# A change to a kernel

A Trainium2 kernel in raw Bass. Each change is traced through the code before it is run; then its result is given, and at the end why.

## The inputs

The reference program's inputs, by name, type and shape:

~~~text
x: float32 [32, 64, 1024]
itok_B_0_15: int32 [32]
L0_cond_weights: float32 [16, 64, 64]
L0_ffn_w: float32 [1024, 1024]
L0_ffn_b: float32 [1024]
L1_cond_weights: float32 [16, 64, 64]
L1_ffn_q_weight: int32 [1024, 1024]
L1_ffn_q_scale: float32 [16384]
L1_ffn_bias: float32 [1024]
L1_ffn_lora_A: float32 [8, 1024]
L1_ffn_lora_B: float32 [1024, 8]
~~~

## The kernel

This version passes the check below. Parts that the changes do not touch are left out, as marked.

~~~python
from contextlib import ExitStack
import numpy as np
import concourse.bass as bass
from concourse import mybir
F32 = mybir.dt.float32
F32R = mybir.dt.float32r
I32 = mybir.dt.int32
ALU = mybir.AluOpType
ACT = mybir.ActivationFunctionType
P = 128
BANK = 512
THRESHOLD = 0.05
LORA_SCALING = 32.0 / 8.0
NF4_LEVELS = [-1.0, -0.6961928009986877, -0.5250730514526367, -0.39491748809814453,
              -0.28444138169288635, -0.18477343022823334, -0.09105003625154495, 0.0,
              0.07958029955625534, 0.16093020141124725, 0.24611230194568634, 0.33791524171829224,
              0.44070982933044434, 0.5626170039176941, 0.7229568362236023, 1.0]
NF4_ZERO = 7
def line_through(a, level_a, b, level_b):
    f = np.float32
    want = (f(level_a), f(level_b))
    def near(v):
        up = down = f(v)
        yield up
        for _ in range(200):
            up, down = np.nextafter(up, f(9)), np.nextafter(down, f(-9))
            yield up
            yield down
# ... lines 29 to 33 left out
def nf4_lines():
    f = np.float32
    lv = [f(x) for x in NF4_LEVELS]
    z = NF4_ZERO
    def first_line(a, b):
        want = abs(lv[a]), abs(lv[b])
        middle = (float(want[1]) - float(want[0])) / (b - a)
        for i in range(-8, 9):
            slope = f(middle + i * float(np.spacing(f(abs(middle)))))
            offset = f(-a * float(slope))
            add = f(float(want[0]) - (a * float(slope) + float(offset)))
            if all(f(f(q * float(slope) + float(offset)) + add) == w for q, w in zip((a, b), want)):
                return (float(slope), float(offset)), float(add)
        raise ValueError("no such line")
    sides = []
    for way in (1, -1):
        line, add = first_line(z + way, z + 2 * way)
        lines = [line]
        for k in (3, 5, 7):
            a, b = z + way * k, z + way * (k + 1)
            lines.append(line_through(a, abs(lv[a]), b, abs(lv[b])) if b >= 0 else (-0.5, 1.0))
        sides.append((lines, add))
    for q in range(16):
        value = []
        for lines, add in sides:
            first, *others = (f(q * float(f(s)) + float(f(o))) for s, o in lines)
            value.append(max(f(first + f(add)), *others, f(0)))
        assert value[0] - value[1] == lv[q], q
    return sides
def build(nc, x, itok, mix0, w0, b0, mix1, q_weight, q_scale, b1, lora_a, lora_b, out):
    B, C, T = x.shape
    NCOND = mix0.shape[0]
    G = q_scale.shape[0] * 64 // T // T * (T // 64)
    R = lora_a.shape[0]
    NT = B * C // P
    KB = T // P
    NH = T // BANK
    HB = KB // NH
    ND = KB * NH
    GH = G // NH
    NL = 4
    NC = NL - 1
    LR = 2
    SP = 3
    QS = 3
    NM = 4
    LAST = 2 * NT - 1
    F = 4
    XS = 4
    WARM = 10
    SB = NT + 4
    NP = (2 * NT - SB) // 2
    assert C * 2 == P and NH == 2 and ND == NT and G == 16 and R == 8
    sides = nf4_lines()
    x_v = x.rearrange("(t s) c f -> t (s c) f", s=2)
    out_v = out.rearrange("(t s) c f -> t (s c) f", s=2)
    w0_v = w0.rearrange("(k p) o -> k p o", p=P)
    q_v = q_weight.rearrange("(h o p) (k i) -> h k p o i", h=NH, p=P, i=P)
    scale_v = q_scale.rearrange("(o p g) -> p o g", p=P, g=G)
    lora_b_v = lora_b.rearrange("(o p) r -> p o r", p=P)
    BOTH = (2, 4, 6)
    SIGNED = tuple(k for k in range(KB) if k not in BOTH)
    ABS = (0, 1, 3, 2, 5, 4, 7, 6)
    B11, B21, B22, B12, T1, T2, T3, T4 = range(8)
    PIECES = [(j + HB * (r // 2), (0, 1, 1, 0)[r]) for j in range(HB) for r in range(4)]
    BLOCK = (B11, B12, B22, B21)
    A12, A11, S1, S2, S3, S4, A22 = range(7)
    PRODUCTS = ((A12, B21, 0), (A11, B11, 1), (S1, T1, 2), (S2, T2, 3), (S3, T3, 0), (S4, B22, 1),
                (A22, T4, 2))
    NPR = len(PRODUCTS)
    U, V = range(2)
    TAKES = ((0, 0, 0), (1, 0, 0), (3, U, None), (2, V, None), (4, 1, 0), (4, 1, 1), (5, 0, 1), (6, 1, 0))
    NTK = len(TAKES)
    SUMS = ((U, 1, 0), (V, 1, 1), (V, 0, 1))
    W_ORDER = (T1, T2, B11, B21, B22, T3, B12)
    NTS = 12
    COMPLETE = ((T1, 3), (T3, 5), (T2, 6), (T4, 10))
    def share(total, m):
        m = min(m, NH * NT - 3)
        whole = 3 * NH * F + 10 * (NH * (NT - F) - 3)
        return total * (3 * min(m, NH * F) + 10 * max(0, m - NH * F)) // whole
    def sums_by(m):
        return NTS * HB * (m - NH * NT) // (NH * (SB - NT))
    def ready_in(d):
        return next(m for m in range(NH * NT) if share(2 * NC * ND, m + 1) >= 2 * NC * (d + 1))
    def turned_in(d):
        return max(NH * F, ready_in(d) + 2)
    def bank_of(q):
        if q >= NH * NT:
            return q % F
        return q % F if q < 2 * F else (q - 2 * F) % 3
    def had_bank(q):
        return max((p for p in range(q) if bank_of(p) == bank_of(q)), default=-1)
    with ExitStack() as ctx:
        def sb(name, shape, dt, until=ctx):
            return until.enter_context(nc.sbuf_tensor(name, shape, dt))
        def ps(name, shape):
            return ctx.enter_context(nc.psum_tensor(name, shape, F32))
        def sem(name):
            return ctx.enter_context(nc.semaphore(name))
        tok = sb("tok", [1, B], I32)
        b_raw = sb("b_raw", [P, KB, R], F32)
        X = sb("X", [P, XS, T], F32)
        hh = sb("hh", [P, 2, KB, P], F32R)
        hl = sb("hl", [P, 2, KB, P], F32R)
        ys = sb("ys", [P, F, BANK], F32)
        col_scale = sb("col_scale", [P, T], F32)
        bias = sb("bias", [P, T], F32)
        bias1 = sb("bias1", [P, T], F32)
        mix = sb("mix", [P, NM, P], F32)
        loraA = sb("loraA", [P, T], F32R)
        loraB = sb("loraB", [P, T], F32R)
        scales = sb("scales", [P, KB, G], F32)
        ident = sb("ident", [P, P], F32)
        ones = sb("ones", [P, P], F32)
        q_raw = sb("q_raw", [P, QS, HB, P], I32)
        side_p = sb("side_p", [P, SP, BANK], F32)
        side_n = sb("side_n", [P, BANK], F32)
        with ExitStack() as first_use:
            T0 = sb("T0", [P, NH, KB, BANK], F32R, first_use)
        W_T4 = sb("W_T4", [P, 2, HB, BANK], F32R)
        side_S1 = sb("side_S1", [P, 2, BANK], F32R)
        plain_sums = sb("plain_sums", [P, NH * KB - 2 * HB - 2, BANK], F32)
        with ExitStack() as first_use:
            x_first = sb("x_first", [P, F, T], F32, first_use)
        W01 = sb("W01", [P, NPR, 2, HB // 2, BANK], F32R)
        with ExitStack() as first_use:
            w_in = sb("w_in", [P, KB, T], F32, first_use)
            h23 = sb("h23", [P, 2, 2, KB, P], F32R, first_use)
            a_in = sb("a_in", [P, T], F32, first_use)
            b_wide = sb("b_wide", [P, KB, P], F32, first_use)
        W23 = sb("W23", [P, NPR, 2, HB // 2, BANK], F32R)
        def w1(part, c, j):
            if c == T4:
                return W_T4[:, part, j, :]
            return (W01, W23)[j // 2][:, W_ORDER.index(c), part, j % 2, :]
        def w_raw(k, n):
            return w_in[:, k, n * BANK:(n + 1) * BANK]
        a_raw = a_in[:, :]
        def high(g):
            if g in (2, 3):
                return h23[:, 0, g - 2, :, :]
            return hh[:, g % 2, :, :]
        def low(g):
            if g in (2, 3):
                return h23[:, 1, g - 2, :, :]
            return hl[:, g % 2, :, :]
        def x_of(g):
            if g < F:
                return x_first[:, g, :]
            return X[:, g % XS, :]
        def half(g, n):
            return x_of(g)[:, n * BANK:(n + 1) * BANK]
        def side(o, part):
            places = {A12: (0, 0), A11: (0, 1), S2: (1, 0), S3: (1, 1)}
            if o in places:
                buf, h = places[o]
                return (hh, hl)[part][:, buf, h * HB:(h + 1) * HB, :]
            if o == S1:
                at = side_S1[:, part, :]
            else:
                at = w1(part, B12, {S4: 0, A22: 2}[o])
            return at.rearrange("p (b c) -> p b c", b=HB)
        def plain(i):
            return plain_sums[:, i, :]
        xT = ps("xT", [P, NH, HB, P])
# ... lines 200 to 202 left out
        wT_flat = acc[:, 3, :]
        def turned(g, h):
            if g in (1, 3):
                return acc[:, 2 + h, :].rearrange("p (b c) -> p b c", b=HB)
            if g >= SB and g % 2:
                return spare[:, h, :].rearrange("p (b c) -> p b c", b=HB)
            return xT[:, h, :, :]
        def turned_flat(g, h):
            return turned(g, h).rearrange("p b c -> p (b c)")
        def flat(h):
            return xT[:, h, :, :].rearrange("p b c -> p (b c)")
# ... lines 214 to 216 left out
        s_spill = [sem(f"s_spill{t}") for t in range(F)]
# ... lines 218 to 229 left out
        s_xT = sem("s_xT")
        s_hh = sem("s_hh")
        s_hl = sem("s_hl")
        s_acc = sem("s_acc")
        s_ys = sem("s_ys")
        s_xb = sem("s_xb")
# ... lines 236 to 245 left out
        s_abs = sem("s_abs")
        s_sign = sem("s_sign")
        s_neg = sem("s_neg")
        s_T0 = sem("s_T0")
# ... lines 250 to 256 left out
        s_loraB = sem("s_loraB")
        s_line = sem("s_line")
        s_max = sem("s_max")
        s_lev = sem("s_lev")
        s_wn = sem("s_wn")
        s_wT = sem("s_wT")
        s_Wh = sem("s_Wh")
        s_Wl = sem("s_Wl")
        s_res1 = sem("s_res1")
        s_T = sem("s_T")
        s_Th = sem("s_Th")
        def need(eng, s, v):
            if v > 0:
                eng.wait_ge(s, v)
        def bank_free(eng, q):
            left = had_bank(q)
            if left >= NH * NT:
                eng.wait_ge(s_res1, left - NH * NT + 1)
            elif left >= 0:
                eng.wait_ge(s_ys, left + 1)
        def tile_done(eng, t):
            eng.wait_ge(s_res0, F + t + 1 if t < F else NH * (t + 1))
        def t_plain(c):
            return plain({T1: 1, T3: 3, T2: 4, T4: 5}[c])
        def sum_of(i):
            return ys[:, i, :]
        def arrived(eng, g):
            if g < F:
                eng.wait_ge(s_x0[g], 16)
            else:
                eng.wait_ge(s_xin[g % XS], 16 * (g // XS))
        def left_count(g):
            return 16 * (g // XS + (1 if g >= SB + 2 * (NP - 1) else 0))
        def taken(p, a):
            return NTK * p + a + 1
        def load_condition(eng, g, s):
            table = mix1 if g >= NT else mix0
            c = eng.value_load(tok[0:1, 2 * (g % NT) + s:2 * (g % NT) + s + 1],
                               min_val=0, max_val=NCOND - 1)
            eng.dma_start(mix[s * C:(s + 1) * C, g % NM, s * C:(s + 1) * C],
                          table[bass.ds(c, 1)].rearrange("a c d -> c (a d)")
                          ).then_inc(s_mix[g % NM], 16)
        def load_weights(eng, k, n):
            eng.dma_start(w_raw(k, n), w0_v[k][:, n * BANK:(n + 1) * BANK]).then_inc(s_win[n * KB + k], 16)
        def last_of(tile, n=None):
            return max(a for a in range(NTK) if TAKES[a][1] == tile and TAKES[a][2] is not None
                       and n in (None, TAKES[a][2]))
        block = ctx.enter_context(nc.Block())
        @block.sync
        def _(sp):
            def load_x(g):
                if g < F:
                    sp.dma_start(x_of(g), x_v[g]).then_inc(s_x0[g], 16)
                    return
                if g // XS > 1:
                    sp.wait_ge(s_left[g % XS], left_count(g - XS))
                src = out_v[g - NT] if g >= NT else x_v[g]
                sp.dma_start(x_of(g), src).then_inc(s_xin[g % XS], 16)
            def load_mix(g):
                need(sp, s_xT, NH * (g - NM + 1))
                for s in range(2):
                    load_condition(sp, g, s)
            def load_q(d):
                k, n = PIECES[d]
                need(sp, s_line, 2 * NL * (d - QS + 1))
                sp.dma_start(q_raw[:, d % QS, :, :], q_v[n, k]).then_inc(s_qin[d % QS], 16)
            def spill(t):
                tile_done(sp, t)
                sp.dma_start(out_v[t], x_of(t)).then_inc(s_spill[t] if t < F else s_left[t % XS], 16)
            def store_one(g):
                sp.wait_ge(s_res1, NH * (g - NT + 1))
                sp.dma_start(out_v[g - NT], x_of(g)).then_inc(s_left[g % XS], 16)
            def store(p, tile):
                g = SB + 2 * p + tile
                sp.wait_ge(s_take, taken(p, last_of(tile)))
                sp.dma_start(out_v[g - NT], x_of(g)).then_inc(s_left[g % XS], 16)
            def store_half(p, tile, n):
                g = SB + 2 * p + tile
                sp.wait_ge(s_take, taken(p, last_of(tile, n)))
                sp.dma_start(out_v[g - NT][:, n * BANK:(n + 1) * BANK], half(g, n)
                             ).then_inc(s_left[g % XS], 16)
# ... lines 338 to 409 left out
            for t in range(F):
                sp.wait_ge(s_spill[t], 16)
            for k in range(XS):
                g = max(g for g in range(F, LAST + 1) if g % XS == k)
                sp.wait_ge(s_left[k], left_count(g))
        @block.gpsimd
        def _(pool):
            def add_bias(g):
                arrived(pool, g)
                pool.wait_ge(s_b1 if g >= NT else s_b0, 16)
                pool.wait_ge(s_xT, NH * (g + 1))
                pool.tensor_tensor(x_of(g), x_of(g), (bias1 if g >= NT else bias)[:, :], ALU.add
                                   ).then_inc(s_xb, 1)
            def result_half(q):
                t, n = q % F, q // F
                pool.wait_ge(s_xb, t + 1)
                pool.wait_ge(s_ys, q + 1)
                pool.tensor_tensor(half(t, n), half(t, n), ys[:, t, :], ALU.add).then_inc(s_res0, 1)
            def result(g):
                pool.wait_ge(s_xb, g + 1)
                pool.wait_ge(s_ys, NH * (g + 1))
                at = NH * g % F
                pool.tensor_tensor(x_of(g), x_of(g),
                                   ys[:, at:at + NH, :].rearrange("p a f -> p (a f)"), ALU.add
                                   ).then_inc(s_res0, NH)
            def sums(n, start, stop):
                cols = slice(n * BANK, (n + 1) * BANK)
                for j in range(start, stop):
                    pool.wait_ge(s_abs, n * KB + j + 1)
                    if j == 1:
                        pool.tensor_tensor(col_scale[:, cols], w_raw(ABS[0], n), w_raw(ABS[1], n),
                                           ALU.add).then_inc(s_sum, 1)
                    else:
                        pool.wait_ge(s_sum, n * (KB - 1) + j - 1)
                        pool.tensor_tensor(col_scale[:, cols], col_scale[:, cols],
                                           w_raw(ABS[j], n), ALU.add).then_inc(s_sum, 1)
            def weight(d):
                k, n = PIECES[d]
                lev = side_p[:, d % SP, :]
                pool.wait_ge(s_max, 2 * NC * (d + 1))
                pool.tensor_tensor(lev, lev, side_n[:, :], ALU.subtract).then_inc(s_lev, 1)
                pool.wait_ge(s_lev, d + 1)
                sc = scales[:, n * HB:(n + 1) * HB, 2 * k:2 * k + 2].unsqueeze(3).to_broadcast(
                    [P, HB, 2, P // 2])
                lev4 = lev.rearrange("p (o g i) -> p o g i", o=HB, g=2)
                pool.tensor_tensor(lev4, lev4, sc, ALU.mult).then_inc(s_wn, 1)
            def weights_of(m):
                for d in range(ND):
                    if ready_in(d) == m:
                        weight(d)
            def low_side(p, i):
                o = (S1, S2, S3, S4)[i - 1]
                pool.wait_ge(s_sideh, NPR * p + o + 1)
                pool.tensor_tensor(side(o, 1).rearrange("p b c -> p (b c)"), plain(i),
                                   side(o, 0).rearrange("p b c -> p (b c)").bitcast(F32), ALU.subtract
                                   ).then_inc(s_Sl, 1)
            def add_sum(p, i):
                which, tile, n = SUMS[i]
                pool.wait_ge(s_xb, SB + 2 * p + tile + 1)
                pool.wait_ge(s_take, taken(p, 2 + which))
                t = half(SB + 2 * p + tile, n)
                pool.tensor_tensor(t, t, sum_of(which), ALU.add).then_inc(s_sum2, 1)
            pool.memset(ident[:, :], 0.0).then_inc(s_zero, 1)
            pool.wait_ge(s_zero, 1)
# ... lines 474 to 519 left out
        def _(act):
            def high_x(g, h):
                act.wait_ge(s_xT, NH * g + h + 1)
                if g >= F and h == 0:
                    act.wait_ge(s_acc, F + g - 3 if g < F + 2 else NH * (g - 1))
                act.activation(high(g)[:, h * HB:(h + 1) * HB, :], turned(g, h), ACT.Copy
                               ).then_inc(s_hh, 1)
            def signs(n, k):
                i = n * KB + k
                act.wait_ge(s_win[i], 16)
                need(act, s_T0, i - 1)
                act.activation(spare[:, i % 2, :], w_raw(k, n), ACT.Sign).then_inc(s_sign, 1)
                act.wait_ge(s_sign, n * len(SIGNED) + SIGNED.index(k) + 1)
            def absolute(n, k):
                if k in BOTH:
                    act.wait_ge(s_T0, n * KB + k + 1)
                act.activation(w_raw(k, n), w_raw(k, n), ACT.Abs).then_inc(s_abs, 1)
            def colscale(n):
                act.wait_ge(s_colsum, n + 1)
                act.activation(col_scale[:, n * BANK:(n + 1) * BANK], flat(n), ACT.Copy,
                               scale=1.0 / T).then_inc(s_colscale, 1)
            def lines(start, stop):
                for u in range(start, stop):
                    d, number = divmod(u, 2 * NL)
                    sign, j = divmod(number, NL)
                    slope, offset = sides[sign][0][j]
                    if number == 0:
                        act.wait_ge(s_qin[d % QS], 16 * (d // QS + 1))
                    if j == 0 and sign == 0:
                        need(act, s_wT, d - SP + 1)
                        dst = side_p[:, d % SP, :]
                    elif j == 0:
                        need(act, s_lev, d)
                        dst = side_n[:, :]
                    else:
                        c = NC * sign + j - 1
                        need(act, s_max, 2 * NC * d + c - LR + 1)
                        if d == 0:
                            act.wait_ge(s_T0, NH * KB)
                        dst = spare[:, c % LR, :]
                    act.activation(dst, q_raw[:, d % QS, :, :].rearrange("p o i -> p (o i)"), ACT.Copy,
                                   scale=slope, bias=offset).then_inc(s_line, 1)
            def high_w(d):
                act.wait_ge(s_wT, d + 1)
                if d == 0:
                    act.wait_ge(s_acc, NH * F)
                act.activation(w1(0, BLOCK[d % 4], d // 4), wT_flat, ACT.Copy).then_inc(s_Wh, 1)
            def high_sums(start, stop):
                for u in range(start, stop):
                    j, step = divmod(u, NTS)
                    for c, at in COMPLETE:
                        if step + 1 == at:
                            act.wait_ge(s_T, u + 1)
                            if u + 1 == COMPLETE[0][1]:
                                for t in range(F):
                                    act.wait_ge(s_spill[t], 16)
                            act.activation(w1(0, c, j), t_plain(c), ACT.Copy).then_inc(s_Th, 1)
            def high_A(p, o, h):
                g = SB + 2 * p + (o == A22)
                act.wait_ge(s_xT, NH * g + h + 1)
                if p == 0:
                    act.wait_ge(s_acc, NH * SB if o == A22 else NH * (SB - 1))
                else:
                    act.wait_ge(s_prod, NPR * (p - 1) + o + 1)
                act.activation(side(o, 0), turned(g, h), ACT.Copy).then_inc(s_sideh, 1)
            def copy_A21(p):
                act.wait_ge(s_xT, NH * (SB + 2 * p + 1) + 1)
                if p == 0:
                    act.wait_ge(s_T, NTS * HB)
                else:
                    act.wait_ge(s_S, 4 * p)
                act.activation(plain(0), turned_flat(SB + 2 * p + 1, 0), ACT.Copy).then_inc(s_c21, 1)
            def high_S(p, i):
                o = (S1, S2, S3, S4)[i - 1]
                act.wait_ge(s_S, 4 * p + i)
                if p == 0:
                    act.wait_ge(s_acc, NH * SB)
                else:
                    act.wait_ge(s_prod, NPR * (p - 1) + o + 1)
                act.activation(side(o, 0).rearrange("p b c -> p (b c)"), plain(i), ACT.Copy
                               ).then_inc(s_sideh, 1)
            def copy_product(p):
                act.wait_ge(s_prod, NPR * p + 2)
                if p == 0:
                    act.wait_ge(s_res0, NH * NT)
                else:
                    act.wait_ge(s_take, taken(p - 1, 2))
                act.activation(sum_of(2), acc[:, PRODUCTS[1][2], :], ACT.Copy).then_inc(s_p1, 1)
            def left_A(p):
                high_A(p, A12, 1)
                high_A(p, A11, 0)
            def left_S(p):
                copy_A21(p)
                for i in range(1, 5):
                    high_S(p, i)
                high_A(p, A22, 1)
# ... lines 616 to 651 left out
            colscale(0)
            signs(1, 5)
            absolute(1, 5)
            absolute(1, 4)
            signs(1, 7)
            absolute(1, 7)
            absolute(1, 6)
            act.wait_ge(s_ain, 64)
            act.activation(loraA[:, :], a_raw, ACT.Copy).then_inc(s_ah, 1)
            per = 2 * NL * ND
            for g in range(SB):
                if g == 1:
                    colscale(1)
                if g == 2:
                    for h in range(NH):
                        act.wait_ge(s_bT, h + 1)
                        act.activation(loraB[:, h * BANK:(h + 1) * BANK], flat(h), ACT.Copy
                                       ).then_inc(s_loraB, 1)
                for m in (NH * g, NH * g + 1):
                    for d in range(ND):
                        if turned_in(d) == m - 1:
                            high_w(d)
                    if F <= g < SB - 1 and m % NH == 0:
                        high_x(g + 1, 0)
                        high_x(g + 1, 1)
                    elif m == NH * SB - 2:
                        left_A(0)
                    if g < NT:
                        lines(share(per, m), share(per, m + 1))
                    else:
                        high_sums(sums_by(m), sums_by(m + 1))
                    if m == NH * F - 2:
                        high_x(F, 0)
                        high_x(F, 1)
            left_S(0)
            for p in range(NP):
                copy_product(p)
                if p + 1 < NP:
                    left_A(p + 1)
                    left_S(p + 1)
        @block.vector
        def _(dve):
            def low_x(g, h):
                dve.wait_ge(s_hh, NH * g + h + 1)
                blocks = slice(h * HB, (h + 1) * HB)
                dve.tensor_tensor(low(g)[:, blocks, :], turned(g, h),
                                  high(g)[:, blocks, :].bitcast(F32), ALU.subtract
                                  ).then_inc(s_hl, 1)
            def ternary(n, k):
                i = n * KB + k
                if k in SIGNED:
                    dve.wait_ge(s_abs, n * KB + ABS.index(k) + 1)
                else:
                    dve.wait_ge(s_win[i], 16)
                    need(dve, s_T0, i - 1)
                    dve.tensor_scalar(spare[:, i % 2, :], w_raw(k, n), -THRESHOLD, None, ALU.is_le
                                      ).then_inc(s_neg, 1)
                    dve.wait_ge(s_neg, n * len(BOTH) + BOTH.index(k) + 1)
                dve.scalar_tensor_tensor(T0[:, n, k, :], w_raw(k, n), THRESHOLD, spare[:, i % 2, :],
                                         ALU.is_ge, ALU.mult if k in SIGNED else ALU.subtract
                                         ).then_inc(s_T0, 1)
            def leave_y(q):
                n = q // F if q < 2 * F else q % NH
                dve.wait_ge(s_acc, q + 1)
                if q >= NH * NT:
                    g = q // NH
# ... lines 718 to 723 left out
                dve.tensor_tensor(ys[:, q % F, :], acc[:, bank_of(q), :],
                                  col_scale[:, n * BANK:(n + 1) * BANK], ALU.mult).then_inc(s_ys, 1)
            def maxima(start, stop):
                for v in range(start, stop):
                    d, c = divmod(v, 2 * NC)
                    sign, j = divmod(c, NC)
                    dst = side_n[:, :] if sign else side_p[:, d % SP, :]
                    dve.wait_ge(s_line, 2 * NL * d + NL * sign + j + 2)
                    if j > 0:
                        dve.wait_ge(s_max, v)
                    if j == 0:
                        ins = dve.scalar_tensor_tensor(dst, dst, sides[sign][1], spare[:, c % LR, :],
                                                       ALU.add, ALU.max)
                    elif j == 1:
                        ins = dve.scalar_tensor_tensor(dst, dst, 0.0, spare[:, c % LR, :],
                                                       ALU.max, ALU.max)
                    else:
                        ins = dve.tensor_tensor(dst, dst, spare[:, c % LR, :], ALU.max)
                    ins.then_inc(s_max, 1)
            def low_w(d):
                at = (BLOCK[d % 4], d // 4)
                dve.wait_ge(s_Wh, d + 1)
                dve.tensor_tensor(w1(1, *at), wT_flat, w1(0, *at).bitcast(F32), ALU.subtract
                                  ).then_inc(s_Wl, 1)
            def sums_of_blocks(start, stop):
                for u in range(start, stop):
                    j, step = divmod(u, NTS)
                    def block(c, part):
                        return w1(part, c, j).bitcast(F32)
                    def combine(out, a, b, op, after):
                        dve.wait_ge(s_T, NTS * j + after) if j or after else None
                        dve.tensor_tensor(out, a, b, op).then_inc(s_T, 1)
                    def low_part(c):
                        dve.wait_ge(s_Th, 4 * j + 1 + [i for i, _ in COMPLETE].index(c))
                        dve.tensor_tensor(w1(1, c, j), t_plain(c), block(c, 0), ALU.subtract
                                          ).then_inc(s_T, 1)
                    if step == 0:
                        dve.wait_ge(s_Wl, 4 * (j + 1))
                        dve.wait_ge(s_acc, NH * NT)
                        combine(plain(0), block(B12, 0), block(B12, 1), ALU.add, 0)
                    elif step == 1:
                        combine(plain(1), plain(0), block(B11, 0), ALU.subtract, 1)
                    elif step == 2:
                        combine(plain(1), plain(1), block(B11, 1), ALU.subtract, 2)
                    elif step == 3:
                        combine(plain(2), block(B22, 0), block(B22, 1), ALU.add, 0)
                    elif step == 4:
                        combine(plain(3), plain(2), plain(0), ALU.subtract, 4)
                    elif step == 5:
                        combine(plain(4), plain(2), plain(1), ALU.subtract, 4)
                    elif step == 6:
                        low_part(T1)
                    elif step == 7:
                        combine(plain(5), block(B21, 0), plain(4), ALU.subtract, 6)
                    elif step == 8:
                        low_part(T3)
                    elif step == 9:
                        combine(plain(5), plain(5), block(B21, 1), ALU.add, 8)
                    elif step == 10:
                        low_part(T2)
                    else:
                        low_part(T4)
            def low_A(p, o, h):
                g = SB + 2 * p + (o == A22)
                dve.wait_ge(s_sideh, NPR * p + o + 1)
                dve.tensor_tensor(side(o, 1), turned(g, h), side(o, 0).bitcast(F32), ALU.subtract
                                  ).then_inc(s_Al, 1)
            def sum_S(p, i):
                g = SB + 2 * p
                if p > 0:
                    dve.wait_ge(s_Sl, 4 * (p - 1) + i)
                if i == 1:
                    dve.wait_ge(s_c21, p + 1)
                    dve.wait_ge(s_xT, NH * (g + 2))
                    ins = dve.tensor_tensor(plain(1), turned_flat(g + 1, 1), plain(0), ALU.add)
                if i == 2:
                    dve.wait_ge(s_S, 4 * p + 1)
                    ins = dve.tensor_tensor(plain(2), plain(1), turned_flat(g, 0), ALU.subtract)
                if i == 3:
                    ins = dve.tensor_tensor(plain(3), turned_flat(g, 0), plain(0), ALU.subtract)
                if i == 4:
                    dve.wait_ge(s_S, 4 * p + 2)
                    ins = dve.tensor_tensor(plain(4), turned_flat(g, 1), plain(2), ALU.subtract)
                ins.then_inc(s_S, 1)
            def take(p, a):
                i, tile, n = TAKES[a]
                dve.wait_ge(s_prod, NPR * p + i + 1)
                bank = acc[:, PRODUCTS[i][2], :]
                if i == 1:
# ... lines 813 to 830 left out
                t = half(SB + 2 * p + tile, n)
                dve.tensor_tensor(t, t, bank, ALU.add).then_inc(s_take, 1)
            for where, value in ((mix[:, :, :], 0.0), (b_wide[:, :, :], 0.0), (ones[:, :], 1.0),
                                 (a_raw, 0.0)):
# ... lines 835 to 865 left out
            for c in (32, 96):
                dve.tensor_tensor(b_wide[:, :, c:c + R], b_raw[:, :, :], b_wide[:, :, 0:R],
                                  ALU.subtract).then_inc(s_b4, 1)
            dve.wait_ge(s_ah, 1)
            dve.tensor_tensor(loraA[64:P, :], a_raw[64:P, :], loraA[64:P, :].bitcast(F32),
                              ALU.subtract).then_inc(s_al, 1)
            leave_y(2)
            per = 2 * NC * ND
            for g in range(SB):
                for m in (NH * g, NH * g + 1):
                    if g >= F:
                        leave_y(m - 1)
                    for d in range(ND):
                        if turned_in(d) == m - 1:
                            low_w(d)
                    if F <= g < SB - 1 and m % NH == 0:
                        low_x(g + 1, 0)
                        low_x(g + 1, 1)
                    elif m == NH * SB - 2:
                        low_A(0, A12, 1)
                        low_A(0, A11, 0)
                    if g < NT:
                        maxima(share(per, m), share(per, m + 1))
                    else:
                        sums_of_blocks(sums_by(m), sums_by(m + 1))
                    if m == NH * SB - 1:
                        for i in range(1, 5):
                            sum_S(0, i)
                    if m == NH * F - 2:
                        low_x(F, 0)
                        low_x(F, 1)
                    if g < F and m % NH == 0:
                        leave_y(F - 1 + g)
            leave_y(NH * SB - 1)
            low_A(0, A22, 1)
            for p in range(NP):
                for a in range(NTK):
                    take(p, a)
                    if p + 1 < NP and a == 5:
                        low_A(p + 1, A12, 1)
                        low_A(p + 1, A11, 0)
                    if p + 1 < NP and a == 6:
                        for i in range(1, 5):
                            sum_S(p + 1, i)
# ... lines 910 to 912 left out
        def _(pe):
            def mixed(g):
# ... lines 915 to 922 left out
                elif g == SB + 1:
                    pe.wait_ge(s_max, 2 * NC * ND)
                elif g > SB + 1:
                    p = (g - SB) // 2 - 1
# ... lines 927 to 933 left out
            def first(g, n, h):
# ... lines 935 to 945 left out
                if h == 1:
                    mm.then_inc(s_acc, 1)
            def main(g, n):
                q = NH * g + n
# ... lines 950 to 952 left out
                for k in range(KB):
                    if g < NT:
                        terms = [(high(g), T0[:, n, k, :]), (low(g), T0[:, n, k, :])]
                    else:
                        if g == NT:
                            pe.wait_ge(s_Wl, PIECES.index((k, n)) + 1)
                        c = ((B11, B12), (B21, B22))[k // HB][n]
                        wh, wl = w1(0, c, k % HB), w1(1, c, k % HB)
                        terms = [(high(g), wh), (low(g), wh), (high(g), wl)]
                    for j, (a, b) in enumerate(terms):
                        mm = pe.matmul(acc[:, bank_of(q), :], a[:, k, :], b,
                                       start=(k == 0 and j == 0),
                                       stop=(k == KB - 1 and j == len(terms) - 1))
                mm.then_inc(s_acc, 1)
            def left_ready(p, o):
                if o in (A12, A11, A22):
                    pe.wait_ge(s_Al, 3 * p + {A12: 1, A11: 2, A22: 3}[o])
                else:
                    pe.wait_ge(s_Sl, 4 * p + {S1: 1, S2: 2, S3: 3, S4: 4}[o])
            def right_ready(c):
                if c in (T1, T2, T3, T4):
                    pe.wait_ge(s_T, NTS * (HB - 1) + {T1: 7, T3: 9, T2: 11, T4: 12}[c])
            def bank_left(p, i):
                bank = PRODUCTS[i][2]
                had = [k for k in range(NPR) if PRODUCTS[k][2] == bank]
                before = [k for k in had if k < i]
                if before:
                    pe.wait_ge(s_take, taken(p, max(a for a in range(NTK) if TAKES[a][0] == before[-1])))
                elif p > 0:
                    pe.wait_ge(s_take, taken(p - 1, max(a for a in range(NTK) if TAKES[a][0] == had[-1])))
                else:
                    q = max(q for q in range(NH * SB) if bank_of(q) == bank)
                    pe.wait_ge(s_res1, q - NH * NT + 1)
            def product(p, i):
# ... lines 987 to 998 left out
            def column_sums(n):
                pe.wait_ge(s_sum, (n + 1) * (KB - 1))
                pe.wait_ge(s_fill, 3)
                pe.wait_ge(s_hl, NH * 3)
                pe.matmul(flat(n), ones[:, :], col_scale[:, n * BANK:(n + 1) * BANK],
                          start=True, stop=True).then_inc(s_colsum, 1)
            def turn_b():
                pe.wait_ge(s_ident, 1)
                pe.wait_ge(s_b4, 5)
                pe.wait_ge(s_colscale, NH)
                for o in range(KB):
                    mm = pe.transpose(xT[:, o // HB, o % HB, :], b_wide[:, o, :], ident[:, :])
                    if o % HB == HB - 1:
                        mm.then_inc(s_bT, 1)
            def turn_w(d):
                k, n = PIECES[d]
                pe.wait_ge(s_wn, d + 1)
                pe.wait_ge(s_ys, NH * F)
                need(pe, s_Wl, d)
                for j in range(HB):
                    pe.matmul(wT[:, j, :], side_p[:, d % SP, j * P:(j + 1) * P], ident[:, :],
                              is_transpose=True, start=(j == 0), stop=False)
                pe.matmul(wT_flat, loraA[:, k * P:(k + 1) * P], loraB[:, n * BANK:(n + 1) * BANK],
                          start=False, stop=True).then_inc(s_wT, 1)
            pe.wait_ge(s_ident, 1)
            for _ in range(WARM):
                pe.matmul(acc[:, 0, 0:P], ident[:, :], ident[:, :], start=True, stop=True)
            mixed(0)
            mixed(1)
# ... lines 1028 to 1064 left out
def kernel(**inputs):
# ... lines 1066 to 1073 left out
    for name in names:
        a = _np.ascontiguousarray(inputs[name])
        arrays[f"in_{name}"] = a
        args.append(nc.dram_tensor(f"in_{name}", a.shape, _mybir.dt.from_np(a.dtype),
                                   kind="ExternalInput").ap())
    shape = arrays["in_x"].shape
    args.append(nc.dram_tensor("out_0", shape, _mybir.dt.float32, kind="ExternalOutput").ap())
# ... lines 1081 to 1084 left out
~~~

## The check

Each version is built for the chip and then run in the instruction-level simulator with its race detector on. The run must end, and the outputs must be finite and agree with the reference within bounds. A version can fail by a data race, a semaphore race, a deadlock, NaN or inf, wrong values, a read of memory that it has not written, or a refusal by the build. The simulator fills memory that was never written with NaN and refuses most reads of bytes that still belong to an earlier tile. The race detector takes semaphore waits and drains, with what follows from them, as order. Queue order serves between TensorE's matmuls and transposes, except in the row-tile case below; on another engine it does not order a compute instruction's write after an earlier compute instruction's read, whatever the distance. It also counts as data races, when nothing orders them, two engines on one PSUM bank and 32-partition quadrant, reads included; two matmuls from different row tiles of one tiling mode into one bank and quadrant; and two Pool instructions in which different Q7 cores both read or both write the same 16 partitions, the cores being counted from each operand's start partition. A wait on an engine's compute instruction covers its earlier compute instructions. Most reads of SBUF or PSUM bytes last written under another tensor's name are refused, padding included.

## Change 1, to the kernel above

~~~diff
--- before.py
+++ after.py
@@ -81,7 +81,7 @@
     F = 4
     XS = 4
     WARM = 10
-    SB = NT + 4
+    SB = NT + 2
     NP = (2 * NT - SB) // 2
     assert C * 2 == P and NH == 2 and ND == NT and G == 16 and R == 8
     sides = nf4_lines()
@@ -105,15 +105,16 @@
     TAKES = ((0, 0, 0), (1, 0, 0), (3, U, None), (2, V, None), (4, 1, 0), (4, 1, 1), (5, 0, 1), (6, 1, 0))
     NTK = len(TAKES)
     SUMS = ((U, 1, 0), (V, 1, 1), (V, 0, 1))
-    W_ORDER = (T1, T2, B11, B21, B22, T3, B12)
-    NTS = 12
-    COMPLETE = ((T1, 3), (T3, 5), (T2, 6), (T4, 10))
+    W_ORDER = [(B11, 1), (B12, 1), (B21, 1), (B22, 1), (B11, 0), (B12, 0), (B21, 0), (B22, 0),
+               (T1, 0), (T1, 1), (T2, 0), (T2, 1), (T3, 0), (T3, 1)]
+    NTS = 6
+    SUMS_BY = (0, 8, 15, 21, NTS * HB + 1)
     def share(total, m):
         m = min(m, NH * NT - 3)
         whole = 3 * NH * F + 10 * (NH * (NT - F) - 3)
         return total * (3 * min(m, NH * F) + 10 * max(0, m - NH * F)) // whole
     def sums_by(m):
-        return NTS * HB * (m - NH * NT) // (NH * (SB - NT))
+        return SUMS_BY[m - NH * NT]
     def ready_in(d):
         return next(m for m in range(NH * NT) if share(2 * NC * ND, m + 1) >= 2 * NC * (d + 1))
     def turned_in(d):
@@ -151,22 +152,28 @@
         side_n = sb("side_n", [P, BANK], F32)
         with ExitStack() as first_use:
             T0 = sb("T0", [P, NH, KB, BANK], F32R, first_use)
+        with ExitStack() as second_use:
+            W_T4_sums = sb("W_T4_sums", [P, 2, HB, BANK], F32, second_use)
         W_T4 = sb("W_T4", [P, 2, HB, BANK], F32R)
         side_S1 = sb("side_S1", [P, 2, BANK], F32R)
-        plain_sums = sb("plain_sums", [P, NH * KB - 2 * HB - 2, BANK], F32)
+        plain_sums = sb("plain_sums", [P, 5, BANK], F32)
         with ExitStack() as first_use:
             x_first = sb("x_first", [P, F, T], F32, first_use)
-        W01 = sb("W01", [P, NPR, 2, HB // 2, BANK], F32R)
+        with ExitStack() as second_use:
+            W01_sums = sb("W01_sums", [P, 2 * NPR, 2, BANK], F32, second_use)
+        W01 = sb("W01", [P, 2 * NPR, 2, BANK], F32R)
         with ExitStack() as first_use:
             w_in = sb("w_in", [P, KB, T], F32, first_use)
             h23 = sb("h23", [P, 2, 2, KB, P], F32R, first_use)
             a_in = sb("a_in", [P, T], F32, first_use)
             b_wide = sb("b_wide", [P, KB, P], F32, first_use)
-        W23 = sb("W23", [P, NPR, 2, HB // 2, BANK], F32R)
+        with ExitStack() as second_use:
+            W23_sums = sb("W23_sums", [P, 2 * NPR, 2, BANK], F32, second_use)
+        W23 = sb("W23", [P, 2 * NPR, 2, BANK], F32R)
         def w1(part, c, j):
             if c == T4:
                 return W_T4[:, part, j, :]
-            return (W01, W23)[j // 2][:, W_ORDER.index(c), part, j % 2, :]
+            return (W01, W23)[j // 2][:, W_ORDER.index((c, j % 2)), part, :]
         def w_raw(k, n):
             return w_in[:, k, n * BANK:(n + 1) * BANK]
         a_raw = a_in[:, :]
@@ -263,8 +270,16 @@
         s_Wh = sem("s_Wh")
         s_Wl = sem("s_Wl")
         s_res1 = sem("s_res1")
-        s_T = sem("s_T")
-        s_Th = sem("s_Th")
+        s_asis = sem("s_asis")
+        s_T13 = sem("s_T13")
+        s_T13h = sem("s_T13h")
+        s_T13l = sem("s_T13l")
+        s_T2 = sem("s_T2")
+        s_T2h = sem("s_T2h")
+        s_T2l = sem("s_T2l")
+        s_T4 = sem("s_T4")
+        s_T4h = sem("s_T4h")
+        s_T4l = sem("s_T4l")
         def need(eng, s, v):
             if v > 0:
                 eng.wait_ge(s, v)
@@ -276,8 +291,10 @@
                 eng.wait_ge(s_ys, left + 1)
         def tile_done(eng, t):
             eng.wait_ge(s_res0, F + t + 1 if t < F else NH * (t + 1))
-        def t_plain(c):
-            return plain({T1: 1, T3: 3, T2: 4, T4: 5}[c])
+        def as_is(c, j):
+            if c == T4:
+                return W_T4_sums[:, 1, j, :]
+            return (W01_sums, W23_sums)[j // 2][:, W_ORDER.index((c, j % 2)), 1, :]
         def sum_of(i):
             return ys[:, i, :]
         def arrived(eng, g):
@@ -563,17 +580,25 @@
                 act.wait_ge(s_wT, d + 1)
                 if d == 0:
                     act.wait_ge(s_acc, NH * F)
+                if d == 4:
+                    for t in range(F):
+                        act.wait_ge(s_spill[t], 16)
                 act.activation(w1(0, BLOCK[d % 4], d // 4), wT_flat, ACT.Copy).then_inc(s_Wh, 1)
-            def high_sums(start, stop):
-                for u in range(start, stop):
-                    j, step = divmod(u, NTS)
-                    for c, at in COMPLETE:
-                        if step + 1 == at:
-                            act.wait_ge(s_T, u + 1)
-                            if u + 1 == COMPLETE[0][1]:
-                                for t in range(F):
-                                    act.wait_ge(s_spill[t], 16)
-                            act.activation(w1(0, c, j), t_plain(c), ACT.Copy).then_inc(s_Th, 1)
+            def keep_block(d):
+                j, r = divmod(d, 4)
+                act.activation(as_is((T2, T3)[r], j), wT_flat, ACT.Copy).then_inc(s_asis, 1)
+            def high_T13(d):
+                j, r = divmod(d, 4)
+                act.wait_ge(s_T13, 2 * j + r)
+                act.activation(w1(0, (T1, T3)[r - 1], j), wT_flat, ACT.Copy).then_inc(s_T13h, 1)
+            def high_T24(u):
+                j, step = divmod(u, NTS)
+                if step == 1:
+                    act.wait_ge(s_T2, 2 * (j + 1))
+                    act.activation(w1(0, T2, j), as_is(T2, j), ACT.Copy).then_inc(s_T2h, 1)
+                elif step == 5:
+                    act.wait_ge(s_T4, 2 * (j + 1))
+                    act.activation(w1(0, T4, j), as_is(T4, j), ACT.Copy).then_inc(s_T4h, 1)
             def high_A(p, o, h):
                 g = SB + 2 * p + (o == A22)
                 act.wait_ge(s_xT, NH * g + h + 1)
@@ -585,7 +610,7 @@
             def copy_A21(p):
                 act.wait_ge(s_xT, NH * (SB + 2 * p + 1) + 1)
                 if p == 0:
-                    act.wait_ge(s_T, NTS * HB)
+                    act.wait_ge(s_acc, NH * NT)
                 else:
                     act.wait_ge(s_S, 4 * p)
                 act.activation(plain(0), turned_flat(SB + 2 * p + 1, 0), ACT.Copy).then_inc(s_c21, 1)
@@ -671,15 +696,21 @@
                     for d in range(ND):
                         if turned_in(d) == m - 1:
                             high_w(d)
+                            if d % 4 < 2:
+                                keep_block(d)
                     if F <= g < SB - 1 and m % NH == 0:
                         high_x(g + 1, 0)
                         high_x(g + 1, 1)
                     elif m == NH * SB - 2:
                         left_A(0)
+                    for d in range(ND):
+                        if turned_in(d) == m - 1 and d % 4 in (1, 2):
+                            high_T13(d)
                     if g < NT:
                         lines(share(per, m), share(per, m + 1))
                     else:
-                        high_sums(sums_by(m), sums_by(m + 1))
+                        for u in range(sums_by(m), sums_by(m + 1)):
+                            high_T24(u)
                     if m == NH * F - 2:
                         high_x(F, 0)
                         high_x(F, 1)
@@ -745,44 +776,49 @@
                 dve.wait_ge(s_Wh, d + 1)
                 dve.tensor_tensor(w1(1, *at), wT_flat, w1(0, *at).bitcast(F32), ALU.subtract
                                   ).then_inc(s_Wl, 1)
-            def sums_of_blocks(start, stop):
-                for u in range(start, stop):
-                    j, step = divmod(u, NTS)
-                    def block(c, part):
-                        return w1(part, c, j).bitcast(F32)
-                    def combine(out, a, b, op, after):
-                        dve.wait_ge(s_T, NTS * j + after) if j or after else None
-                        dve.tensor_tensor(out, a, b, op).then_inc(s_T, 1)
-                    def low_part(c):
-                        dve.wait_ge(s_Th, 4 * j + 1 + [i for i, _ in COMPLETE].index(c))
-                        dve.tensor_tensor(w1(1, c, j), t_plain(c), block(c, 0), ALU.subtract
-                                          ).then_inc(s_T, 1)
-                    if step == 0:
-                        dve.wait_ge(s_Wl, 4 * (j + 1))
-                        dve.wait_ge(s_acc, NH * NT)
-                        combine(plain(0), block(B12, 0), block(B12, 1), ALU.add, 0)
-                    elif step == 1:
-                        combine(plain(1), plain(0), block(B11, 0), ALU.subtract, 1)
-                    elif step == 2:
-                        combine(plain(1), plain(1), block(B11, 1), ALU.subtract, 2)
-                    elif step == 3:
-                        combine(plain(2), block(B22, 0), block(B22, 1), ALU.add, 0)
-                    elif step == 4:
-                        combine(plain(3), plain(2), plain(0), ALU.subtract, 4)
-                    elif step == 5:
-                        combine(plain(4), plain(2), plain(1), ALU.subtract, 4)
-                    elif step == 6:
-                        low_part(T1)
-                    elif step == 7:
-                        combine(plain(5), block(B21, 0), plain(4), ALU.subtract, 6)
-                    elif step == 8:
-                        low_part(T3)
-                    elif step == 9:
-                        combine(plain(5), plain(5), block(B21, 1), ALU.add, 8)
-                    elif step == 10:
-                        low_part(T2)
-                    else:
-                        low_part(T4)
+            def sum_T13(d):
+                j, r = divmod(d, 4)
+                dve.wait_ge(s_asis, 2 * (j + 1))
+                dve.tensor_tensor(wT_flat, wT_flat, as_is((T2, T3)[r - 1], j), ALU.subtract
+                                  ).then_inc(s_T13, 1)
+            def low_T13(d):
+                j, r = divmod(d, 4)
+                c = (T1, T3)[r - 1]
+                dve.wait_ge(s_T13h, 2 * j + r)
+                dve.tensor_tensor(w1(1, c, j), wT_flat, w1(0, c, j).bitcast(F32), ALU.subtract
+                                  ).then_inc(s_T13l, 1)
+            def low_T4(j):
+                dve.wait_ge(s_T4h, j + 1)
+                dve.tensor_tensor(w1(1, T4, j), as_is(T4, j), w1(0, T4, j).bitcast(F32), ALU.subtract
+                                  ).then_inc(s_T4l, 1)
+            def sum_T24(u):
+                j, step = divmod(u, NTS)
+                if u == NTS * HB:
+                    low_T4(HB - 1)
+                elif step == 0:
+                    dve.wait_ge(s_T13l, 2 * (j + 1))
+                    dve.tensor_tensor(as_is(T2, j), as_is(T2, j), w1(0, T3, j).bitcast(F32), ALU.add
+                                      ).then_inc(s_T2, 1)
+                elif step == 1:
+                    dve.wait_ge(s_T2, 2 * j + 1)
+                    dve.tensor_tensor(as_is(T2, j), as_is(T2, j), w1(1, T3, j).bitcast(F32), ALU.add
+                                      ).then_inc(s_T2, 1)
+                elif step == 2 and j > 0:
+                    low_T4(j - 1)
+                elif step == 3:
+                    dve.wait_ge(s_T2, 2 * (j + 1))
+                    dve.wait_ge(s_Wl, 4 * (j + 1))
+                    dve.wait_ge(s_acc, NH * NT)
+                    dve.tensor_tensor(as_is(T4, j), w1(0, B21, j).bitcast(F32), as_is(T2, j), ALU.subtract
+                                      ).then_inc(s_T4, 1)
+                elif step == 4:
+                    dve.wait_ge(s_T2h, j + 1)
+                    dve.tensor_tensor(w1(1, T2, j), as_is(T2, j), w1(0, T2, j).bitcast(F32), ALU.subtract
+                                      ).then_inc(s_T2l, 1)
+                elif step == 5:
+                    dve.wait_ge(s_T4, 2 * j + 1)
+                    dve.tensor_tensor(as_is(T4, j), as_is(T4, j), w1(1, B21, j).bitcast(F32), ALU.add
+                                      ).then_inc(s_T4, 1)
             def low_A(p, o, h):
                 g = SB + 2 * p + (o == A22)
                 dve.wait_ge(s_sideh, NPR * p + o + 1)
@@ -878,16 +914,22 @@
                     for d in range(ND):
                         if turned_in(d) == m - 1:
                             low_w(d)
+                            if d % 4 in (1, 2):
+                                sum_T13(d)
                     if F <= g < SB - 1 and m % NH == 0:
                         low_x(g + 1, 0)
                         low_x(g + 1, 1)
                     elif m == NH * SB - 2:
                         low_A(0, A12, 1)
                         low_A(0, A11, 0)
+                    for d in range(ND):
+                        if turned_in(d) == m - 1 and d % 4 in (1, 2):
+                            low_T13(d)
                     if g < NT:
                         maxima(share(per, m), share(per, m + 1))
                     else:
-                        sums_of_blocks(sums_by(m), sums_by(m + 1))
+                        for u in range(sums_by(m), sums_by(m + 1)):
+                            sum_T24(u)
                     if m == NH * SB - 1:
                         for i in range(1, 5):
                             sum_S(0, i)
@@ -970,8 +1012,12 @@
                 else:
                     pe.wait_ge(s_Sl, 4 * p + {S1: 1, S2: 2, S3: 3, S4: 4}[o])
             def right_ready(c):
-                if c in (T1, T2, T3, T4):
-                    pe.wait_ge(s_T, NTS * (HB - 1) + {T1: 7, T3: 9, T2: 11, T4: 12}[c])
+                if c in (T1, T3):
+                    pe.wait_ge(s_T13l, 2 * HB)
+                elif c == T2:
+                    pe.wait_ge(s_T2l, HB)
+                elif c == T4:
+                    pe.wait_ge(s_T4l, HB)
             def bank_left(p, i):
                 bank = PRODUCTS[i][2]
                 had = [k for k in range(NPR) if PRODUCTS[k][2] == bank]
@@ -1015,6 +1061,10 @@
                 pe.wait_ge(s_wn, d + 1)
                 pe.wait_ge(s_ys, NH * F)
                 need(pe, s_Wl, d)
+                if d % 4 == 1:
+                    pe.wait_ge(s_asis, 2 * (d // 4) + 1)
+                elif d % 4 in (2, 3):
+                    pe.wait_ge(s_T13l, 2 * (d // 4) + d % 4 - 1)
                 for j in range(HB):
                     pe.matmul(wT[:, j, :], side_p[:, d % SP, j * P:(j + 1) * P], ident[:, :],
                               is_transpose=True, start=(j == 0), stop=False)
~~~

### Trace

1. Hunks in order.
 - SB becomes NT+2; this moves the start of the product phase, NP and the s_left counts.
 - W_ORDER becomes 14 (block, parity) pairs, NTS is 6, and SUMS_BY replaces the formula.
 - W_T4_sums, W01_sums and W23_sums are scoped buffers placed before W_T4, W01 and W23. plain_sums shrinks from 6 slots to 5, and W01 and W23 are re-indexed.
 - s_T and s_Th give way to s_asis and the T13, T2 and T4 families. as_is replaces t_plain.
 - ACT gains keep_block, high_T13 and high_T24, plus a spill wait at d == 4. copy_A21(0) waits on s_acc.
 - DVE gains sum_T13 (in place in wT_flat), low_T13, low_T4 and sum_T24.
 - PE gets new waits in right_ready and turn_w.

2. Sizes. NH == 2 gives T = 1024, so KB = 8, HB = 4, ND = 16 and NT = 16. SB is 18 and NP is (32-18)/2 = 7. PIECES for one j run B11, B12, B22, B21, matching BLOCK.

3. Is the algebra preserved? keep_block stores B11 in as_is(T2) and B12 in as_is(T3). sum_T13 gives B12-B11 = T1, then B22-B12 = T3. Step 0 and step 1 form B11+T3 = B22-T1 = T2. Step 3 and step 5 form B21-T2 = T4. These are the old expressions, so the values agree to rounding.

4. Is wT_flat protected in PSUM? For j = 0, d = 1: low_w waits s_Wh 2, and sum_T13 waits s_asis 2, which comes from keep_block(1), after high_w(1) on ACT. It writes wT_flat after low_w(1) on the same DVE queue has read it. low_w(1) has no wait between its read and this write: s_Wh and s_asis come from ACT instructions that do not wait for low_w(1). The stated check does not take DVE queue order as ordering a write after an earlier read. `dve.wait_ge(s_asis, 2 * (j + 1))` therefore leaves this pair open. For d = 2 the s_asis wait is already met, so keep_block gives no order against ACT, but low_w(2)'s wait on s_Wh 3 covers high_w(2). The DVE pair low_w(2), sum_T13(2) is open again.

5. Do the T13 waits count correctly? high_T13(1) waits s_T13 1 and high_T13(2) waits 2; for j = 3 they are 7 and 8. low_T13 uses the same values on s_T13h. turn_w(2) waits s_T13l 1 and turn_w(3) waits 2, so PE overwrites wT only after DVE finishes. turn_w(1) waits s_asis 1, covering keep_block(0); turn_w(4) waits s_Wl 4, after block 3. No missing increment appears.

6. Does T24 close? SUMS_BY gives u = 0..7, 8..14, 15..20, 21..24 for m = 32..35, with u = 24 handled by low_T4(3). On ACT divmod(24, 6) is step 0, so nothing is issued. For j = 0, step 3 reads as_is(T2, 0), that is W01_sums[:, 10, 1, :]. Step 4 writes w1(1, T2, 0), that is W01[:, 10, 1, :], the same bytes. Its only wait is `dve.wait_ge(s_T2h, j + 1)`, satisfied by ACT after s_T2 2, from step 1. Step 3 increments s_T4, which step 4 does not wait on. The pairs u = 3,4; 9,10; 15,16; 21,22 are adjacent with nothing between. This is a second unordered write after a read under the stated rule. The deleted code put an s_T wait before each combine.

7. Does the layout still hold? T0 is 2*8*512*4 = 32768 bytes. After its scope ends, W_T4 (16384), side_S1 (4096) and plain_sums occupy its place. Previously plain_sums was 6*2048 = 12288, and the sum was exactly 32768. Now it is 10240, and the sum is 30720. W_T4_sums is released before W_T4, so it adds nothing. With scoped release, x_first starts 2048 bytes before T0 ends.

8. Are those bytes live together? The overlap is T0[:, 1, 7, :] against x_first[:, 0, 0:512], which is half(0, 0). T0(1,7) is written by ternary(1, 7) on DVE during setup and read by every n = 1 main with g < NT. half(0, 0) is loaded by sync, rewritten by Pool in add_bias(0) and result_half(0), and read by spill(0) after s_res0 reaches 5. add_bias(0) waits on s_x0, s_b0 and s_xT, none of which covers ternary(1, 7). result_half(0) waits s_xb 1 and s_ys 1, which do not need ternary(1, 7) either. The printed ternary waits name s_abs, or s_win, s_T0 and s_neg, not Pool's s_xb or s_res0. So Pool and DVE touch the same bytes unordered. Whichever lands last also leaves the other name's reader with foreign bytes.

9. Remaining places, W01 side. x_first's 16384 bytes lie under W01 indices 0..3, the j = 1 blocks. The s_spill waits at d == 4 cover their first write. j = 0 blocks start at index 4, beyond x_first. as_is(T2, 0) and as_is(T3, 0) are indices 10 and 12, also beyond.

10. W23 is 14*2*2048 = 57344 bytes; w_in + h23 + a_in + b_wide is 32768+16384+4096+4096 = 57344. That layout matches. Index changes keep w1 slices at [P, BANK], so side() rearranges as before. T4's bytes lie in T0's first half; `dve.wait_ge(s_acc, NH * NT)` at step 3 precedes as_is(T4).

11. copy_A21(0) writes plain(0) after s_acc 32, when T0 is dead, and no sum of weight blocks uses plain any more. Highest plain index used is 4, so five slots suffice for access. right_ready thresholds 8, 4 and 4 equal the totals produced.

12. Weighing. The strongest fault is the 2048-byte overlap of T0 and x_first, met in the first tiles, with unordered Pool and DVE accesses. The same-engine pairs in steps 4 and 6 are also unordered under the check. A refused read under another tensor's name is the rival symptom of the overlap. The forecast is a data race.

Verdict before the run: it fails with a data race (chance of passing: 6 in 100).

### Result

The version failed with a data race.

~~~text
RaceCondition: Single-core race (core 0)
READ(x_first) without proper synchronization with prior op WRITE(T0) which is DVE instruction #36, but this READ is only synchronized with DVE instructions through #35.
Prior Instruction I-2360 : DVE TensorScalarPtr wait:S[s_abs]>=15 out=[dt.float32r@T0_set+7680:[[8192, 128], [1, 512]]] in=[dt.float32@w_in_set+7680:[[8192, 128], [1, 512]], 0.05, dt.float32@spare_set+512:[[1024, 128], [1, 512]]] op0=AluOpType.is_ge reverse0=False op1=AluOpType.mult reverse1=False apply_transpose=False is_tensor_scalar_addr=False is_scalar_tensor_tensor=True is_tensor_tensor_scan=False negate_second_output=False  update:S[s_T0]++1
Current Instruction I-1184 :  PL TensorTensor wait:S[s_xT]>=2 out=[dt.float32@x_first_set:[[4096, 128], [1, 1024]]] in=[dt.float32@x_first_set:[[4096, 128], [1, 1024]], dt.float32@bias_set:[[1024, 128], [1, 1024]]] op=AluOpType.add  update:S[s_xb]++1
~~~

## Trying a fix

Steps 7 and 8 found it: T0+7680 is T0[:, 1, 7, :], written by ternary(1, 7) (s_abs 15); add_bias(0) waits only s_xT 2. Six plain_sums slots restore 32768 bytes. Steps 4 and 6 lack DVE waits; keep_block and low_w also read bank 3 unordered.

~~~diff
--- before.py
+++ after.py
@@ -157,5 +157,5 @@
         W_T4 = sb("W_T4", [P, 2, HB, BANK], F32R)
         side_S1 = sb("side_S1", [P, 2, BANK], F32R)
-        plain_sums = sb("plain_sums", [P, 5, BANK], F32)
+        plain_sums = sb("plain_sums", [P, 6, BANK], F32)
         with ExitStack() as first_use:
             x_first = sb("x_first", [P, F, T], F32, first_use)
@@ -775,4 +775,6 @@
                 at = (BLOCK[d % 4], d // 4)
                 dve.wait_ge(s_Wh, d + 1)
+                if d % 4 < 2:
+                    dve.wait_ge(s_asis, 2 * (d // 4) + d % 4 + 1)
                 dve.tensor_tensor(w1(1, *at), wT_flat, w1(0, *at).bitcast(F32), ALU.subtract
                                   ).then_inc(s_Wl, 1)
@@ -780,4 +782,5 @@
                 j, r = divmod(d, 4)
                 dve.wait_ge(s_asis, 2 * (j + 1))
+                dve.wait_ge(s_Wl, d + 1)
                 dve.tensor_tensor(wT_flat, wT_flat, as_is((T2, T3)[r - 1], j), ALU.subtract
                                   ).then_inc(s_T13, 1)
@@ -814,4 +817,5 @@
                 elif step == 4:
                     dve.wait_ge(s_T2h, j + 1)
+                    dve.wait_ge(s_T4, 2 * j + 1)
                     dve.tensor_tensor(w1(1, T2, j), as_is(T2, j), w1(0, T2, j).bitcast(F32), ALU.subtract
                                       ).then_inc(s_T2l, 1)
~~~

The sixth slot puts x_first, W01 and all that follows back where the passing kernel had them, so space is no new risk. low_w now follows keep_block, sum_T13 follows low_w, and step 4 follows step 3. Each awaited increment is issued earlier on its engine without needing the waiter, so no cycle arises. What may remain is a fault from SB = NT + 2 in lines left out. Chance of passing: 80 in 100.

The patched version deadlocked.

~~~text
DeadlockException: Deadlock detected!
simulate(): machine quiescent with 12 timeline(s) still parked — deadlock:
  Core 0: ACT waits for DVE, DVE waits for ACT.
  Core 0: ACT is stuck at I-1760 (Activation, kernel.py:593): s_T13 (Sem185) is 0 and must be >= 1. DVE I-2484 (TensorTensor, kernel.py:785) would add 1, but comes 6 instructions after I-2474, where DVE is stuck; 7 more instructions would add to it.
  Core 0: DVE is stuck at I-2474 (TensorScalarPtr, kernel.py:766): s_line (Sem176) is 29 and must be >= 30. ACT I-1762 (Activation, kernel.py:577) would add 1, but comes 1 instruction after I-1760, where ACT is stuck; 98 more instructions would add to it.
  Core 0: SP is stuck at I-332 (DMACopy, kernel.py:339): s_line (Sem176) is 29 and must be >= 32. ACT I-1762 (Activation, kernel.py:577) would add 1, but comes 1 instruction after I-1760, where ACT is stuck; 98 mor
~~~

### A second try, on top of the first

The race is gone; a deadlock it hid now shows. ACT's I-1760 is high_T13(1), at m = 11, waiting s_T13 1 from sum_T13(1), also at m = 11 on DVE. DVE is still in maxima at m = 10: share(96, 11) = 96*54//234 = 22, so v = 21 is due and waits s_line 24 + 4 + 2 = 30. ACT has issued share(128, 11) = 29 lines; the 30th stands behind high_T13(1). Rounding the two shares down separately leaves ACT at most one line short, harmless until the change put high_T13 ahead of lines. ACT's share must round up: M maxima of 3a+1 or 3a+2 need 4a+2 or 4a+3 lines, and 4/3 of M rounded up gives exactly those. Moving high_T13 behind lines would fail, because lines can need maxima that DVE holds behind low_T13.

~~~diff
--- before.py
+++ after.py
@@ -708,5 +708,5 @@
                             high_T13(d)
                     if g < NT:
-                        lines(share(per, m), share(per, m + 1))
+                        lines(-share(-per, m), -share(-per, m + 1))
                     else:
                         for u in range(sums_by(m), sums_by(m + 1)):
~~~

At the end of m = 10 ACT has issued 30 lines, so DVE finishes v = 21 and reaches sum_T13(1). The total stays 128, and the ranges still join. Of maxima and turns, the early lines need only maxima of the same m, and turns that high_w has already awaited. Risks rest on left-out queues: Pool's weight before lines 84 and 100, sync's spills before high_w(4), and where mixed(16) stands beside turn_w(15), which waits for s_T13l 8. Chance of passing: 66 in 100.

The patched version passed the check.

The run confirms the sixth slot and the rounded-up share together; the patched version was not run on a chip. It cures both faults and keeps the new sums. It gives up the saved slot and the overlap of low_w with keep_block. No run tested the three added DVE waits alone, so their need is not proven. Its forecast named left-out queues as risks; the run met no deadlock there. The first forecast's "no cycle arises" holds only for its added waits. Its "add_bias(0) waits only s_xT 2" is too short: the code also waits for s_x0[0] and s_b0, and the race message shows that none of the waits covers ternary(1, 7).

## Why change 1 failed

Two engines' conflicting accesses need an order from semaphore waits or drains, or from what follows from them; that is the check's rule. What protected these lines before was the size alone: `NH * KB - 2 * HB - 2` is 6 slots, which kept x_first off T0.

A chip would be harmed too: x_first and T0 are both needed during the first tiles, so one overwrites the other in either order.

The second fault's rule is that each engine runs its queue in order, so a new wait must not stand ahead of work that the awaited engine needs before it can give the awaited increment. Before the change no ACT wait on s_T13 stood between two batches of lines.

The trace in hindsight. The cause was right, and steps 7 and 8 had found it.

Step 1 is false in "moves ... the s_left counts": the threshold SB + 2·(NP − 1) is 20 + 10 = 30 before and 18 + 12 = 30 after.

Step 6 is false in "put an s_T wait before each combine": `if j or after else None` gives the first combine none.

Step 5 counted the T13 increments correctly but did not set them against maxima and lines, so it missed the cycle that the second run showed at m = 11.

No message names the same-engine pairs of steps 4 and 6, or the two reads of bank 3 that step 4 passed over. The patched version orders them all, so the runs do not settle whether the check would have refused them.

To carry over. When a change resizes a tensor that pads out a reused region, re-add the bytes on both sides and check which live tensor the next one lands on. When it adds a wait between two engines, check how far each queue has issued what the other needs.
